# A change to a kernel

A Trainium2 kernel in Tile. Each change is traced through the code before it is run; then its result is given, and at the end why.

## The kernel

This version passes the check below. Lines that stand in the diff are not repeated here, as marked.

~~~python
import math
from contextlib import ExitStack
import concourse.bass as bass
import concourse.tile as tile
from concourse import mybir
from concourse.masks import make_identity
from concourse._compat import with_exitstack
F32 = mybir.dt.float32
I32 = mybir.dt.int32
AF = mybir.ActivationFunctionType
ALU = mybir.AluOpType
AX = mybir.AxisListType
PSUM = bass.MemoryType.PSUM
P = 128
D = 256
NH = 16
HD = 16
BLK = 16
FF = 704
HF = FF // 2
HC = [(0, 128), (128, 128), (256, 96)]
HP = 384
LN_EPS = 1e-5
EXP_BITS = 0x7F800000
MAGIC = 1.5 * 2.0**22
BELOW = 1.0 - 2.0**-21
def blocks(ap, n=BLK):
    return ap.rearrange("p (g e) -> p g e", e=n)
def over_blocks(ap, n=BLK):
    return ap.unsqueeze(2).to_broadcast([ap.shape[0], ap.shape[1], n])
@with_exitstack
def kernel_body(
    ctx: ExitStack,
    tc: tile.TileContext,
    x: bass.AP,
    a_wqT: bass.AP,
    a_wkT: bass.AP,
    a_wvT: bass.AP,
    a_wq: bass.AP,
    a_wk: bass.AP,
    a_bq: bass.AP,
    a_bk: bass.AP,
    a_bv: bass.AP,
    a_mapT: bass.AP,
    b_wqT: bass.AP,
    b_wkT: bass.AP,
    b_wvT: bass.AP,
    b_wwT: bass.AP,
    b_wrT: bass.AP,
    b_woT: bass.AP,
    b_bq: bass.AP,
    b_bk: bass.AP,
    b_bv: bass.AP,
    b_bw: bass.AP,
    b_br: bass.AP,
    b_bo: bass.AP,
    w_gate: bass.AP,
    w_up: bass.AP,
    w_down: bass.AP,
    out: bass.AP,
):
# ... lines 62 to 74 stand in the diff
    def ps_mm(name):
# ... lines 76 to 91 stand in the diff
    def load_wT(dst, src):
        nc.scalar.dma_start(dst, src.rearrange("(c p) n -> p c n", p=P))
    def load_row(dst, src):
        nc.scalar.dma_start(dst, src.unsqueeze(0).to_broadcast([P, src.shape[0]]))
    wgT = one([P, KC, FF], "wgT")
    wuT = one([P, KC, FF], "wuT")
# ... lines 98 to 129 stand in the diff
    def transpose_group(dst, src, name):
        for c in range(KC):
            tp = ps_tp(f"{name}_{c}")
            for s in range(S):
                nc.tensor.transpose(
                    tp[:, s * P : (s + 1) * P], src[:, s, c * P : (c + 1) * P], ident
                )
            nc.scalar.copy(dst[:, c, :], tp)
    def quantize(pool, src, dst, p, n, name, wide=1024):
        g = n // BLK
        amax = pool.tile([P, wide // BLK], F32, tag="amax", name=f"amax_{name}")[:p, :g]
        sc = pool.tile([P, wide // BLK], F32, tag="sc", name=f"sc_{name}")[:p, :g]
        rs = pool.tile([P, wide // BLK], F32, tag="rs", name=f"rs_{name}")[:p, :g]
        a = pool.tile([P, wide], F32, tag="qa", name=f"qa_{name}")[:p, :n]
        m = pool.tile([P, wide], F32, tag="qm", name=f"qm_{name}")[:p, :n]
        nc.vector.tensor_reduce(
            amax, blocks(src), AX.X, ALU.max, apply_absolute_value=True
        )
        nc.vector.tensor_scalar(sc, amax, 1.0 / 6.0, 1e-12, ALU.mult, ALU.max)
        nc.vector.reciprocal(rs, sc)
        nc.vector.scalar_tensor_tensor(
            blocks(a), blocks(src), BELOW, over_blocks(rs), ALU.mult, ALU.mult
        )
        nc.vector.tensor_scalar(
            m.bitcast(I32), a.bitcast(I32), EXP_BITS, None, ALU.bitwise_and
        )
        nc.vector.tensor_scalar(m, m, 1.0, MAGIC, ALU.max, ALU.mult)
        nc.vector.tensor_add(a, a, m)
        nc.vector.tensor_sub(a, a, m)
        scb = over_blocks(sc)
        a = blocks(a)
        if len(dst.shape) == 4:
            a = a.rearrange("p (h g) e -> p h g e", h=dst.shape[1])
            scb = scb.rearrange("p (h g) e -> p h g e", h=dst.shape[1])
        nc.gpsimd.tensor_mul(dst, a, scb)
    def prepare_ffn(pool):
        R = FF // 8
        for w, wT, name in ((w_gate, wgT, "g"), (w_up, wuT, "u")):
            for i in range(4):
                raw = pool.tile([P, FF], F32, tag="wraw", name=f"w{name}{i}")[:R, : 2 * D]
                nc.gpsimd.dma_start(
                    raw.rearrange("p (t k) -> p t k", t=2),
# ... lines 172 to 178 stand in the diff
                        nc.tensor.transpose(
                            tp[:, (2 * c + t) * R : (2 * c + t + 1) * R],
                            wq[:, t * D + c * P : t * D + (c + 1) * P],
                            ident[:R, :R],
                        )
                nc.scalar.copy(
                    wT[:, :, 2 * R * i : 2 * R * (i + 1)],
                    tp[:, : 4 * R].rearrange("p (c n) -> p c n", c=2),
                )
        for i in range(2):
# ... lines 189 to 195 stand in the diff
                    nc.tensor.transpose(
                        tp[:n, c * P : (c + 1) * P],
                        wq[:, h * HF + at : h * HF + at + n],
                        ident,
                    )
                nc.scalar.copy(
                    wdT[:, 3 * h : 3 * h + 2, i * P : (i + 1) * P],
                    tp[:, : 2 * P].rearrange("p (c n) -> p c n", c=2),
                )
                n = HC[2][1]
# ... lines 206 to 222 stand in the diff
            mapT = one([P, KC, P], "mapT", ap1)
            nc.gpsimd.memset(mapT, 0.0)
            for h in range(NH):
                o = (h % 8) * HD
# ... lines 227 to 232 stand in the diff
            load_row(grow[:, :D], a_bq)
            load_row(grow[:, D:], a_bk)
# ... lines 235 to 248 stand in the diff
                        nc.tensor.matmul(
                            gram[c][:, : D + 1 - c * P],
                            xn[:, s, c * P : (c + 1) * P],
# ... lines 252 to 259 stand in the diff
            g01 = one([P, P], "g01", ap1)
            nc.vector.tensor_scalar_mul(g01, gram[0][:, P:D], 2.0)
            g11 = one([P, P], "g11", ap1)
            nc.vector.tensor_copy(g11, gram[1][:, :P])
            sums = one([P, KC], "sums", ap1)
            nc.vector.tensor_scalar_mul(sums[:, 0:1], gram[0][:, D : D + 1], 2.0)
            nc.vector.tensor_scalar_mul(sums[:, 1:2], gram[1][:, P : P + 1], 2.0)
            prod = one([P, KC, 2 * D], "prod", ap1)
            for c in range(KC):
                mm = ps_mm(f"gw{c}")
                if c == 0:
                    nc.tensor.matmul(mm, g00, wqkA[:, 0, :], start=True, stop=True)
                else:
                    nc.tensor.matmul(mm, g01, wqkA[:, 0, :], start=True, stop=False)
                    nc.tensor.matmul(mm, g11, wqkA[:, 1, :], start=False, stop=True)
                nc.vector.scalar_tensor_tensor(
                    prod[:, c, :], grow, sums[:, c : c + 1], mm, ALU.mult, ALU.add
                )
            nc.vector.tensor_mul(prod, prod, wqkA)
            part = one([P, 2], "part", ap1)
            nc.vector.tensor_reduce(
                part, prod.rearrange("p c (t m) -> p t c m", t=2), AX.XY, ALU.add
            )
            tot = ps_mm("tot")
            nc.tensor.matmul(tot[:, 0:2], ones, part, start=True, stop=True)
            nc.vector.tensor_mul(grow, grow, grow)
            ssq = one([P, 2], "ssq", ap1)
            nc.vector.tensor_reduce(
# ... lines 288 to 301 stand in the diff
            )
            bmat = one([P, 4, P], "bmat", ap1)
            nc.vector.tensor_copy(bmat, bcol.unsqueeze(2).to_broadcast([P, 4, P]))
            def fold(dst, lhs):
                for t in range(2):
                    mm = ps_mm(f"fold{t}")
                    for c in range(KC):
                        nc.tensor.matmul(
                            mm[:, c * P : (c + 1) * P],
                            lhs(t, c),
                            mapT[:, c, :],
                            start=True,
                            stop=True,
                        )
                    if t == 0:
                        nc.vector.tensor_scalar_mul(dst, mm[:, :D], rn[:, 0:1])
                    else:
                        nc.vector.scalar_tensor_tensor(
                            dst, mm[:, :D], rn[:, 1:2], dst, ALU.mult, ALU.add
                        )
# ... lines 322 to 563 stand in the diff
    (_A + "Wq", (1, 0)),
    (_A + "Wk", (1, 0)),
    (_A + "Wv", (1, 0)),
    (_A + "Wq", (0, 1)),
    (_A + "Wk", (0, 1)),
    (_A + "bq", (0,)),
    (_A + "bk", (0,)),
    (_A + "bv", (0,)),
    (_A + "weights", (0, 2, 1)),
    (_B + "Wq_w", (1, 0)),
    (_B + "Wk_w", (1, 0)),
    (_B + "Wv_w", (1, 0)),
    (_B + "Ww_w", (1, 0)),
    (_B + "Wr_w", (1, 0)),
    (_B + "Wo_w", (1, 0)),
    (_B + "Wq_b", (0,)),
    (_B + "Wk_b", (0,)),
    (_B + "Wv_b", (0,)),
    (_B + "Ww_b", (0,)),
    (_B + "Wr_b", (0,)),
    (_B + "Wo_b", (0,)),
    (_F + "w_gate", (0, 1)),
    (_F + "w_up", (0, 1)),
    (_F + "w_down", (0, 1)),
]
def kernel(**inputs):
    import numpy as _np
    import concourse.bacc as _bacc
    import concourse.tile as _tile
    from concourse import mybir as _mybir
    from concourse.bass_utils import run_bass_kernel_spmd as _run
    nc = _bacc.Bacc("TRN2", target_bir_lowering=False, num_devices=1)
    arrays, args = {}, []
    for i, (name, axes) in enumerate(_INS):
        a = _np.ascontiguousarray(_np.transpose(_np.asarray(inputs[name]), axes))
        key = f"in_{i}_{name}_dram"
        arrays[key] = a
        args.append(
            nc.dram_tensor(key, a.shape, _mybir.dt.from_np(a.dtype), kind="ExternalInput").ap()
        )
    shape = _np.shape(inputs["L0_attn_a_x"])
    args.append(nc.dram_tensor("out_0_dram", shape, F32, kind="ExternalOutput").ap())
    with _tile.TileContext(nc) as tc:
        kernel_body(tc, *args)
    r = _run(nc, [arrays], core_ids=[0])
    return r.results[0]["out_0_dram"]
~~~

## The check

Each version is built for the chip and then run in the instruction-level simulator with its race detector on. The run must end, and the outputs must be finite and agree with the reference within bounds. A version can fail by a data race, a semaphore race, a deadlock, NaN or inf, wrong values, a read of memory that it has not written, or a refusal by the build. The simulator fills memory that was never written with NaN and refuses most reads of bytes that still belong to an earlier tile. Tile gives a tile its slot at its first write; tiles of one tag take their slots in the order in which the code first writes them, while other ready work may be reordered; a deadlock over slots is found when the kernel is built.

## Change 1, to the kernel above

~~~diff
--- before.py
+++ after.py
@@ -62,13 +62,13 @@
     nc = tc.nc
     S, NB, _ = x.shape
     NJ = NB // P
-    NT = NJ * S
     GT = S * P
-    CH = 4
     KC = D // P
+    NV = D + 2 * NH
     wp = ctx.enter_context(tc.tile_pool(name="w", bufs=1))
-    xp = ctx.enter_context(tc.tile_pool(name="x", bufs=1))
+    xp = ctx.enter_context(tc.tile_pool(name="x", bufs=8))
     small = ctx.enter_context(tc.tile_pool(name="small", bufs=4))
+    fp = ctx.enter_context(tc.tile_pool(name="f", bufs=2))
     ps = ctx.enter_context(tc.tile_pool(name="ps", bufs=2, space=PSUM))
     def one(shape, name, pool=wp, dtype=F32):
         return pool.tile(shape, dtype, tag=name, name=name)
@@ -76,16 +76,19 @@
         return ps.tile([P, 512], F32, tag="mm", name=name, bufs=4)
     def ps_tp(name):
         return ps.tile([P, 512], F32, tag="tp", name=name, bufs=2)
-    def ps_out(name):
-        return ps.tile([P, 512], F32, tag="o", name=name, bufs=2)
+    def ps_side(name):
+        return ps.tile([P, 512], F32, tag="side", name=name, bufs=2)
+    def group_tile(name):
+        return fp.tile([P, S, D], F32, tag="tok", name=name, bufs=4)
+    def turned_tile(name):
+        return fp.tile([P, KC, GT], F32, tag="turned", name=name, bufs=6)
     ident = one([P, P], "ident")
     make_identity(nc, ident)
-    nhalf = one([P, 4 * S], "nhalf")
+    nhalf = one([P, S], "nhalf")
     nc.gpsimd.memset(nhalf, -0.5)
-    xj = []
-    for j in range(NJ):
-        xj.append(one([P, S, D], f"x{j}", xp))
-    def load_x(j):
+    xj = {}
+    def load_x(j, name):
+        xj[j] = xp.tile([P, S, D], F32, tag="x", name=f"{name}{j}")
         nc.sync.dma_start(
             xj[j], x[:, j * P : (j + 1) * P, :].rearrange("s p d -> p s d")
         )
@@ -98,32 +101,45 @@
     wdT = one([P, 6, D], "wdT")
     wvz = one([P, KC, 2 * D], "wvz")
     bvz = one([P, 2 * D], "bvz")
-    stats = [one([P, CH * S, 2], f"stats{c}") for c in range(NJ // CH)]
-    rstds = [one([P, CH * S], f"rstd{c}") for c in range(NJ // CH)]
-    def take_stats(j, s):
-        bn = small.tile([P, 6], F32, tag="bn", name=f"bn_{j}_{s}")
-        nc.vector.bn_stats(bn, xj[j][:, s, :])
-        nc.vector.bn_aggr(stats[j // CH][:, (j % CH) * S + s, :], bn)
-    def take_rstd(c, lo, n):
-        v = small.tile([P, CH * S], F32, tag="vare", name=f"vare_{c}_{lo}")[:, :n]
-        t = small.tile([P, CH * S], F32, tag="newt", name=f"newt_{c}_{lo}")[:, :n]
-        y = rstds[c][:, lo : lo + n]
-        nc.gpsimd.tensor_scalar(
-            v, stats[c][:, lo : lo + n, 1], 1.0, LN_EPS, ALU.mult, ALU.add
-        )
-        nc.gpsimd.tensor_tensor(y, v, nhalf[:, :n], ALU.pow)
+    wqkB = one([P, KC, 2 * D], "wqkB")
+    wvgB = one([P, KC, NV], "wvgB")
+    woB = one([P, KC, D], "woB")
+    bqkB = one([P, 2 * D], "bqkB")
+    bvgB = one([P, NV], "bvgB")
+    boB = one([P, D], "boB")
+    lb = one([P, 1], "lb")
+    hqs = [one([P, 2, HP], f"hq{i}", fp) for i in range(3)]
+    for hq in hqs:
+        nc.gpsimd.memset(hq[:, :, HF:], 0.0)
+    norms = {}
+    def new_norm(key, pool=small, bufs=6):
+        kw = dict(bufs=bufs) if pool is small else {}
+        tag = "" if pool is small else f"{key[0]}{key[1]}"
+        mv = pool.tile([P, S, 2], F32, tag="mv" + tag, name=f"mv_{key[0]}{key[1]}", **kw)
+        rstd = pool.tile([P, S], F32, tag="rstd" + tag, name=f"rstd_{key[0]}{key[1]}", **kw)
+        norms[key] = mv, rstd
+    def take_stats(key, xs, s):
+        bn = small.tile([P, 6], F32, tag="bn", name=f"bn_{key[0]}{key[1]}_{s}")
+        nc.vector.bn_stats(bn, xs)
+        nc.vector.bn_aggr(norms[key][0][:, s, :], bn)
+    def take_rstd(key):
+        mv, y = norms[key]
+        v = small.tile([P, S], F32, tag="vare", name=f"vare_{key[0]}{key[1]}")
+        t = small.tile([P, S], F32, tag="newt", name=f"newt_{key[0]}{key[1]}")
+        nc.gpsimd.tensor_scalar(v, mv[:, :, 1], 1.0, LN_EPS, ALU.mult, ALU.add)
+        nc.gpsimd.tensor_tensor(y, v, nhalf, ALU.pow)
         nc.gpsimd.tensor_mul(t, y, y)
         nc.gpsimd.tensor_mul(t, t, v)
         nc.gpsimd.tensor_scalar(t, t, -0.5, 1.5, ALU.mult, ALU.add)
         nc.gpsimd.tensor_mul(y, y, t)
-    def normalize(dst, j):
+    def normalize(dst, key, j):
+        mv, rstd = norms[key]
         for s in range(S):
-            i = (j % CH) * S + s
             nc.vector.tensor_scalar(
                 dst[:, s, :],
                 xj[j][:, s, :],
-                stats[j // CH][:, i, 0:1],
-                rstds[j // CH][:, i : i + 1],
+                mv[:, s, 0:1],
+                rstd[:, s : s + 1],
                 ALU.subtract,
                 ALU.mult,
             )
@@ -172,7 +188,7 @@
                     w[2 * R * i : 2 * R * (i + 1), :].rearrange("(t p) k -> p t k", p=R),
                 )
                 wq = pool.tile([P, FF], F32, tag="wq", name=f"wq{name}{i}")[:R, : 2 * D]
-                quantize(pool, raw, blocks(wq), R, 2 * D, f"w{name}{i}", FF)
+                quantize(fp, raw, blocks(wq), R, 2 * D, f"w{name}{i}")
                 tp = ps_tp(f"tpw{name}{i}")
                 for c in range(KC):
                     for t in range(2):
@@ -189,7 +205,7 @@
             raw = pool.tile([P, FF], F32, tag="wraw", name=f"wd{i}")
             nc.gpsimd.dma_start(raw, w_down[i * P : (i + 1) * P, :])
             wq = pool.tile([P, FF], F32, tag="wq", name=f"wqd{i}")
-            quantize(pool, raw, blocks(wq), P, FF, f"wd{i}", FF)
+            quantize(fp, raw, blocks(wq), P, FF, f"wd{i}")
             for h in range(2):
                 tp = ps_tp(f"tpwd{i}{h}")
                 for c, (at, n) in enumerate(HC):
@@ -206,17 +222,17 @@
                 nc.scalar.copy(
                     wdT[:n, 3 * h + 2, i * P : (i + 1) * P], tp[:n, 2 * P : 3 * P]
                 )
-    def linear_attention_a():
-        with tc.tile_pool(name="a1", bufs=1) as ap1, tc.tile_pool(name="a2", bufs=2) as ap2:
+    def attention_a_sums():
+        with tc.tile_pool(name="a1", bufs=1) as ap1:
             wqkA = one([P, KC, 2 * D], "wqkA", ap1)
-            load_x(0)
-            load_wT(wqkA[:, :, :D], a_wqT)
-            load_wT(wqkA[:, :, D:], a_wkT)
+            for j in range(NJ):
+                load_x(j, "xa")
+                if j == 0:
+                    load_wT(wqkA[:, :, :D], a_wqT)
+                    load_wT(wqkA[:, :, D:], a_wkT)
             bcol = one([P, 4], "bcol", ap1)
             nc.scalar.dma_start(bcol[:, 0:2], a_bq.rearrange("(c p) -> p c", p=P))
             nc.scalar.dma_start(bcol[:, 2:4], a_bk.rearrange("(c p) -> p c", p=P))
-            for j in range(1, NJ):
-                load_x(j)
             wnat = one([P, 2, KC, D], "wnat", ap1)
             load_wT(wnat[:, 0], a_wq)
             load_wT(wnat[:, 1], a_wk)
@@ -227,6 +243,18 @@
                 nc.gpsimd.dma_start(mapT[o : o + HD, h // 8, o : o + HD], a_mapT[h])
             load_wT(wvz[:, :, :D], a_wvT)
             load_row(bvz[:, :D], a_bv)
+            load_wT(wqkB[:, :, :D], b_wqT)
+            load_wT(wqkB[:, :, D:], b_wkT)
+            load_wT(wvgB[:, :, :D], b_wvT)
+            load_wT(wvgB[:, :, D : D + NH], b_wwT)
+            load_wT(wvgB[:, :, D + NH :], b_wrT)
+            load_wT(woB, b_woT)
+            load_row(bqkB[:, :D], b_bq)
+            load_row(bqkB[:, D:], b_bk)
+            load_row(bvgB[:, :D], b_bv)
+            load_row(bvgB[:, D : D + NH], b_bw)
+            load_row(bvgB[:, D + NH :], b_br)
+            load_row(boB, b_bo)
             ones = one([P, P], "ones", ap1)
             nc.gpsimd.memset(ones, 1.0)
             grow = one([P, 2 * D], "grow", ap1)
@@ -235,14 +263,14 @@
             xna = [one([P, S, D + 1], f"xna{i}", ap1) for i in range(2)]
             for t in xna:
                 nc.gpsimd.memset(t[:, :, D:], 1.0)
-            gram = [ps_out(f"gram{c}") for c in range(KC)]
-            xnT = []
+            gram = [ps_side(f"gram{c}") for c in range(KC)]
             for j in range(NJ):
+                new_norm(("a", j), wp)
                 for s in range(S):
-                    take_stats(j, s)
-                take_rstd(j // CH, (j % CH) * S, S)
+                    take_stats(("a", j), xj[j][:, s, :], s)
+                take_rstd(("a", j))
                 xn = xna[j % 2]
-                normalize(xn[:, :, :D], j)
+                normalize(xn[:, :, :D], ("a", j), j)
                 for s in range(S):
                     edge = dict(start=(j + s == 0), stop=(j == NJ - 1 and s == S - 1))
                     for c in range(KC):
@@ -252,8 +280,6 @@
                             xn[:, s, c * P :],
                             **edge,
                         )
-                xnT.append(one([P, KC, GT], f"xnT{j}", ap1))
-                transpose_group(xnT[j], xn[:, :, :D], f"tpA{j}")
             prepare_ffn(ap1)
             g00 = one([P, P], "g00", ap1)
             nc.vector.tensor_copy(g00, gram[0][:, :P])
@@ -288,14 +314,13 @@
                 ssq, grow.rearrange("p (t m) -> p t m", t=2), AX.X, ALU.add
             )
             nc.vector.scalar_tensor_tensor(
-                ssq, ssq, float(NT * P), tot[:, 0:2], ALU.mult, ALU.add
+                ssq, ssq, float(NJ * S * P), tot[:, 0:2], ALU.mult, ALU.add
             )
             rn = one([P, 2], "rn", ap1)
             nc.scalar.activation(rn, ssq, AF.Sqrt)
             nc.vector.reciprocal(rn, rn)
             nc.vector.tensor_mul(ssq, ssq, rn)
             nc.vector.tensor_mul(ssq, ssq, rn)
-            lb = one([P, 1], "lb", ap1)
             nc.vector.tensor_reduce(lb, ssq, AX.X, ALU.add)
             nc.vector.tensor_scalar(
                 lb, lb, -0.5, -math.log(HD), ALU.mult, ALU.add
@@ -322,242 +347,251 @@
             for e in range(KC):
                 fold(wvz[:, e, D:], lambda t, c: wnat[:, t, c, e * P : (e + 1) * P])
             fold(bvz[:, D:], lambda t, c: bmat[:, 2 * t + c, :])
-            for j in range(NJ):
-                for h in range(S // 2):
-                    vz = ap2.tile([P, 2, 2 * D], F32, tag="vz", name=f"vz{j}_{h}")
-                    for i in range(2):
-                        s = 2 * h + i
-                        mm = ps_mm(f"vzp{j}_{s}")
-                        for c in range(KC):
-                            nc.tensor.matmul(
-                                mm,
-                                xnT[j][:, c, s * P : (s + 1) * P],
-                                wvz[:, c, :],
-                                start=(c == 0),
-                                stop=(c == KC - 1),
-                            )
-                        nc.vector.tensor_add(vz[:, i, :], mm, bvz)
-                    e = ap2.tile([P, 2, D], F32, tag="e", name=f"e{j}_{h}")
-                    nc.scalar.activation(e, vz[:, :, D:], AF.Exp, bias=lb)
-                    st = small.tile([P, 2 * NH], F32, tag="st", name=f"st{j}_{h}")
-                    nc.vector.tensor_reduce(
-                        st, e.rearrange("p i (n m) -> p (i n) m", m=HD), AX.X, ALU.add
+    def attention_a(j):
+        xnT = turned_tile(f"xnT{j}")
+        def begin():
+            load_x(j, "x")
+            xn = group_tile(f"xnA{j}")
+            normalize(xn, ("a", j), j)
+            transpose_group(xnT, xn, f"tpA{j}")
+            new_norm(("f1", j))
+        def half(h):
+            vz = fp.tile([P, 2, 2 * D], F32, tag="vz", name=f"vz{j}_{h}")
+            for i in range(2):
+                s = 2 * h + i
+                mm = ps_side(f"vzp{j}_{s}")
+                for c in range(KC):
+                    nc.tensor.matmul(
+                        mm,
+                        xnT[:, c, s * P : (s + 1) * P],
+                        wvz[:, c, :],
+                        start=(c == 0),
+                        stop=(c == KC - 1),
                     )
-                    rst = small.tile([P, 2 * NH], F32, tag="rst", name=f"rst{j}_{h}")
-                    nc.vector.reciprocal(rst, st)
-                    def by_head(ap):
-                        return ap.rearrange("p i (n m) -> p i n m", m=HD)
-                    def heads(ap):
-                        return over_blocks(ap).rearrange("p (i n) m -> p i n m", i=2)
-                    nc.gpsimd.tensor_mul(by_head(e), by_head(vz[:, :, :D]), heads(st))
-                    nc.gpsimd.tensor_mul(by_head(e), by_head(e), heads(rst))
-                    xs = xj[j][:, 2 * h : 2 * h + 2, :]
-                    nc.vector.tensor_add(xs, xs, e)
-                    for i in range(2):
-                        take_stats(j, 2 * h + i)
-    def ffn(k, last):
-        with tc.tile_pool(name=f"f{k}", bufs=2) as fp:
-            hqs = [one([P, 2, HP], f"hq{k}_{i}", fp) for i in range(3)]
-            for hq in hqs:
-                nc.gpsimd.memset(hq[:, :, HF:], 0.0)
-            xqT, hT = {}, {}
-            def project_in(j):
-                if j % CH == 0:
-                    take_rstd(j // CH, 0, CH * S)
-                xn = fp.tile([P, S, D], F32, tag="xn", name=f"xn{k}_{j}")
-                normalize(xn, j)
-                xq = fp.tile([P, S, D], F32, tag="xq", name=f"xq{k}_{j}")
-                quantize(
-                    fp,
-                    xn.rearrange("p s d -> p (s d)"),
-                    blocks(xq.rearrange("p s d -> p (s d)")),
-                    P,
-                    S * D,
-                    f"x{k}_{j}",
-                )
-                xqT[j] = fp.tile([P, KC, GT], F32, tag="xqT", name=f"xqT{k}_{j}")
-                transpose_group(xqT[j], xq, f"tpF{k}_{j}")
-            def hidden(t):
-                j, s = divmod(t, S)
-                h = fp.tile([P, FF], F32, tag="h", name=f"h{k}_{t}")
-                for half in range(2):
-                    cols = slice(half * HF, (half + 1) * HF)
-                    g = ps_mm(f"g{k}_{t}_{half}")
-                    u = ps_mm(f"u{k}_{t}_{half}")
-                    for c in range(KC):
-                        lhs = xqT[j][:, c, s * P : (s + 1) * P]
-                        edge = dict(start=(c == 0), stop=(c == KC - 1))
-                        nc.tensor.matmul(g[:, :HF], lhs, wgT[:, c, cols], **edge)
-                        nc.tensor.matmul(u[:, :HF], lhs, wuT[:, c, cols], **edge)
-                    sil = fp.tile([P, HF], F32, tag="sil", name=f"sil{k}_{t}_{half}")
-                    nc.scalar.activation(sil, g[:, :HF], AF.Silu)
-                    nc.vector.tensor_mul(h[:, cols], sil, u[:, :HF])
-                hq = hqs[t % 3]
-                quantize(
-                    fp,
-                    h,
-                    hq[:, :, :HF].rearrange("p h (g e) -> p h g e", e=BLK),
-                    P,
-                    FF,
-                    f"h{k}_{t}",
-                )
-            def project_out(t):
-                j, s = divmod(t, S)
-                hq = hqs[t % 3]
-                hqT = fp.tile([P, 6, P], F32, tag="hqT", name=f"hqT{k}_{t}")
-                for half in range(2):
-                    tp = ps_tp(f"tph{k}_{t}_{half}")
-                    for c in range(3):
-                        nc.tensor.transpose(
-                            tp[:, c * P : (c + 1) * P],
-                            hq[:, half, c * P : (c + 1) * P],
-                            ident,
-                        )
-                    nc.scalar.copy(
-                        hqT[:, 3 * half : 3 * half + 3, :],
-                        tp[:, :HP].rearrange("p (c n) -> p c n", c=3),
+                nc.vector.tensor_add(vz[:, i, :], mm, bvz)
+            e = fp.tile([P, 2, D], F32, tag="e", name=f"e{j}_{h}")
+            nc.scalar.activation(e, vz[:, :, D:], AF.Exp, bias=lb)
+            st = small.tile([P, 2 * NH], F32, tag="st", name=f"st{j}_{h}")
+            nc.vector.tensor_reduce(
+                st, e.rearrange("p i (n m) -> p (i n) m", m=HD), AX.X, ALU.add
+            )
+            rst = small.tile([P, 2 * NH], F32, tag="rst", name=f"rst{j}_{h}")
+            nc.vector.reciprocal(rst, st)
+            def by_head(ap):
+                return ap.rearrange("p i (n m) -> p i n m", m=HD)
+            def heads(ap):
+                return over_blocks(ap).rearrange("p (i n) m -> p i n m", i=2)
+            nc.gpsimd.tensor_mul(by_head(e), by_head(vz[:, :, :D]), heads(st))
+            nc.gpsimd.tensor_mul(by_head(e), by_head(e), heads(rst))
+            xs = xj[j][:, 2 * h : 2 * h + 2, :]
+            nc.vector.tensor_add(xs, xs, e)
+            for i in range(2):
+                take_stats(("f1", j), xj[j][:, 2 * h + i, :], 2 * h + i)
+        return [begin, lambda: half(0), lambda: half(1)]
+    xqT = {}
+    def ffn_in(k, j):
+        key = (f"f{k}", j)
+        def begin():
+            take_rstd(key)
+            xn = group_tile(f"xn{k}_{j}")
+            normalize(xn, key, j)
+            xq = group_tile(f"xq{k}_{j}")
+            quantize(
+                fp,
+                xn.rearrange("p s d -> p (s d)"),
+                blocks(xq.rearrange("p s d -> p (s d)")),
+                P,
+                S * D,
+                f"x{k}_{j}",
+            )
+            xqT[key] = turned_tile(f"xqT{k}_{j}")
+            transpose_group(xqT[key], xq, f"tpF{k}_{j}")
+            if k == 1:
+                new_norm(("b", j))
+        return [begin]
+    n_hidden = [0]
+    def ffn(k, j, s):
+        key = (f"f{k}", j)
+        tag = f"{k}_{j}_{s}"
+        hq = hqs[n_hidden[0] % 3]
+        n_hidden[0] += 1
+        h = fp.tile([P, FF], F32, tag="h", name=f"h{tag}")
+        for half in range(2):
+            cols = slice(half * HF, (half + 1) * HF)
+            g = ps_mm(f"g{tag}_{half}")
+            u = ps_mm(f"u{tag}_{half}")
+            for c in range(KC):
+                lhs = xqT[key][:, c, s * P : (s + 1) * P]
+                edge = dict(start=(c == 0), stop=(c == KC - 1))
+                nc.tensor.matmul(g[:, :HF], lhs, wgT[:, c, cols], **edge)
+                nc.tensor.matmul(u[:, :HF], lhs, wuT[:, c, cols], **edge)
+            sil = fp.tile([P, HF], F32, tag="sil", name=f"sil{tag}_{half}")
+            nc.scalar.activation(sil, g[:, :HF], AF.Silu)
+            nc.vector.tensor_mul(h[:, cols], sil, u[:, :HF])
+        quantize(
+            fp,
+            h,
+            hq[:, :, :HF].rearrange("p h (g e) -> p h g e", e=BLK),
+            P,
+            FF,
+            f"h{tag}",
+        )
+        def project_out():
+            hqT = fp.tile([P, 6, P], F32, tag="hqT", name=f"hqT{tag}")
+            for half in range(2):
+                tp = ps_tp(f"tph{tag}_{half}")
+                for c in range(3):
+                    nc.tensor.transpose(
+                        tp[:, c * P : (c + 1) * P],
+                        hq[:, half, c * P : (c + 1) * P],
+                        ident,
                     )
-                o = ps_out(f"o{k}_{t}")
-                for i in range(6):
-                    n = HC[i % 3][1]
+                nc.scalar.copy(
+                    hqT[:, 3 * half : 3 * half + 3, :],
+                    tp[:, :HP].rearrange("p (c n) -> p c n", c=3),
+                )
+            o = ps_side(f"o{tag}")
+            for i in range(6):
+                n = HC[i % 3][1]
+                nc.tensor.matmul(
+                    o[:, :D], hqT[:n, i, :], wdT[:n, i, :], start=(i == 0), stop=(i == 5)
+                )
+            xs = xj[j][:, s, :]
+            nc.vector.tensor_add(xs, xs, o[:, :D])
+            if k == 2:
+                nc.sync.dma_start(out[s, j * P : (j + 1) * P, :], xs)
+            else:
+                take_stats(("b", j), xs, s)
+        return project_out
+    def attention_b(j):
+        key = ("b", j)
+        xT = {}
+        def begin():
+            take_rstd(key)
+            xn = group_tile(f"xnB{j}")
+            normalize(xn, key, j)
+            nc.gpsimd.tensor_add(
+                xj[j], xj[j], boB.unsqueeze(1).to_broadcast([P, S, D])
+            )
+            xT[0] = turned_tile(f"xTB{j}")
+            transpose_group(xT[0], xn, f"tpB{j}")
+            xT["qk"] = bp.tile([P, S, 2 * D], F32, tag="qk", name=f"qk{j}", bufs=1)
+            xT["vg"] = bp.tile([P, S, NV], F32, tag="vg", name=f"vg{j}")
+            new_norm(("f2", j))
+        def project_in(s):
+            a, b = ps_side(f"qkp{j}_{s}"), ps_side(f"vgp{j}_{s}")
+            for m, w in ((a, wqkB), (b[:, :NV], wvgB)):
+                for c in range(KC):
                     nc.tensor.matmul(
-                        o[:, :D], hqT[:n, i, :], wdT[:n, i, :], start=(i == 0), stop=(i == 5)
+                        m,
+                        xT[0][:, c, s * P : (s + 1) * P],
+                        w[:, c, :],
+                        start=(c == 0),
+                        stop=(c == KC - 1),
+                    )
+            nc.vector.tensor_add(xT["qk"][:, s, :], a, bqkB)
+            nc.vector.tensor_add(xT["vg"][:, s, :], b[:, :NV], bvgB)
+        def norms_and_gates():
+            q2 = xT["qk"].rearrange("p s f -> p (s f)")
+            n2 = S * 2 * NH
+            ss = bp.tile([P, n2], F32, tag="ss", name=f"ss{j}")
+            for i in range(2):
+                half = slice(i * S * D, (i + 1) * S * D)
+                sq = bp.tile([P, S * D], F32, tag="pp", name=f"sqB{j}_{i}", bufs=3)
+                nc.scalar.activation(sq, q2[:, half], AF.Square)
+                nc.vector.tensor_reduce(
+                    ss[:, i * n2 // 2 : (i + 1) * n2 // 2], blocks(sq), AX.X, ALU.add
+                )
+            nc.vector.tensor_scalar_max(ss, ss, 1e-24)
+            rn = bp.tile([P, n2], F32, tag="rnB", name=f"rnB{j}")
+            nc.scalar.activation(rn, ss, AF.Sqrt)
+            nc.vector.reciprocal(rn, rn)
+            nc.gpsimd.tensor_mul(blocks(q2), blocks(q2), over_blocks(rn))
+            xT["gate"] = bp.tile([P, S, 2 * NH], F32, tag="gate", name=f"gate{j}")
+            nc.scalar.activation(xT["gate"], xT["vg"][:, :, D:], AF.Sigmoid)
+            xT["sc"] = bp.tile([P, S, S * NH], F32, tag="scB", name=f"scB{j}")
+            xT["ob"] = group_tile(f"ob{j}")
+        def scores(s):
+            qk, sc, gate = xT["qk"], xT["sc"], xT["gate"]
+            pr = bp.tile([P, S, D], F32, tag="pp", name=f"pr{j}_{s}", bufs=3)
+            nc.vector.tensor_mul(
+                pr, qk[:, s : s + 1, :D].to_broadcast([P, S, D]), qk[:, :, D:]
+            )
+            nc.vector.tensor_reduce(
+                sc[:, s, :], pr.rearrange("p s (n e) -> p (s n) e", e=HD), AX.X, ALU.add
+            )
+            scs = sc[:, s, :].rearrange("p (t n) -> p t n", n=NH)
+            nc.gpsimd.tensor_mul(scs, scs, gate[:, :, :NH])
+            nc.gpsimd.tensor_mul(
+                scs, scs, gate[:, s : s + 1, NH:].to_broadcast([P, S, NH])
+            )
+        def mix(s):
+            pv = bp.tile([P, S, D], F32, tag="pp", name=f"pv{j}_{s}", bufs=3)
+            nc.gpsimd.tensor_mul(
+                pv.rearrange("p t (n e) -> p t n e", e=HD),
+                xT["vg"][:, :, :D].rearrange("p t (n e) -> p t n e", e=HD),
+                over_blocks(xT["sc"][:, s, :]).rearrange("p (t n) e -> p t n e", n=NH),
+            )
+            nc.vector.tensor_reduce(
+                xT["ob"][:, s, :], pv.rearrange("p t f -> p f t"), AX.X, ALU.add
+            )
+        def project_out():
+            oT = turned_tile(f"oT{j}")
+            transpose_group(oT, xT["ob"], f"tpO{j}")
+            for s in range(S):
+                o = ps_side(f"oB{j}_{s}")
+                for c in range(KC):
+                    nc.tensor.matmul(
+                        o[:, :D],
+                        oT[:, c, s * P : (s + 1) * P],
+                        woB[:, c, :],
+                        start=(c == 0),
+                        stop=(c == KC - 1),
                     )
                 xs = xj[j][:, s, :]
                 nc.vector.tensor_add(xs, xs, o[:, :D])
-                if last:
-                    nc.sync.dma_start(out[s, j * P : (j + 1) * P, :], xs)
-                else:
-                    take_stats(j, s)
-            project_in(0)
-            for t in range(NT + 1):
-                if t < NT:
-                    hidden(t)
-                if t % S == 1 and t // S + 1 < NJ:
-                    project_in(t // S + 1)
-                if t >= 1:
-                    project_out(t - 1)
-    def linear_attention_b():
-        with tc.tile_pool(name="b", bufs=2) as bp:
-            NV = D + 2 * NH
-            xT, qk, vg, ob = {}, {}, {}, {}
-            def project_in(j):
-                if j % CH == 0:
-                    take_rstd(j // CH, 0, CH * S)
-                xn = bp.tile([P, S, D], F32, tag="xn", name=f"xnB{j}")
-                normalize(xn, j)
-                nc.gpsimd.tensor_add(
-                    xj[j], xj[j], boB.unsqueeze(1).to_broadcast([P, S, D])
-                )
-                xT = bp.tile([P, KC, GT], F32, tag="xT", name=f"xTB{j}")
-                transpose_group(xT, xn, f"tpB{j}")
-                qk[j] = bp.tile([P, S, 2 * D], F32, tag="qk", name=f"qk{j}")
-                vg[j] = bp.tile([P, S, NV], F32, tag="vg", name=f"vg{j}")
-                for s in range(S):
-                    a, b = ps_mm(f"qkp{j}_{s}"), ps_mm(f"vgp{j}_{s}")
-                    for c in range(KC):
-                        lhs = xT[:, c, s * P : (s + 1) * P]
-                        edge = dict(start=(c == 0), stop=(c == KC - 1))
-                        nc.tensor.matmul(a, lhs, wqkB[:, c, :], **edge)
-                        nc.tensor.matmul(b[:, :NV], lhs, wvgB[:, c, :], **edge)
-                    nc.vector.tensor_add(qk[j][:, s, :], a, bqkB)
-                    nc.vector.tensor_add(vg[j][:, s, :], b[:, :NV], bvgB)
-            def attend(j):
-                q2 = qk[j].rearrange("p s f -> p (s f)")
-                n2 = S * 2 * NH
-                ss = bp.tile([P, n2], F32, tag="ss", name=f"ss{j}")
-                for i in range(2):
-                    half = slice(i * S * D, (i + 1) * S * D)
-                    sq = bp.tile([P, S * D], F32, tag="sq", name=f"sqB{j}_{i}")
-                    nc.scalar.activation(sq, q2[:, half], AF.Square)
-                    nc.vector.tensor_reduce(
-                        ss[:, i * n2 // 2 : (i + 1) * n2 // 2], blocks(sq), AX.X, ALU.add
-                    )
-                nc.vector.tensor_scalar_max(ss, ss, 1e-24)
-                rn = bp.tile([P, n2], F32, tag="rnB", name=f"rnB{j}")
-                nc.scalar.activation(rn, ss, AF.Sqrt)
-                nc.vector.reciprocal(rn, rn)
-                nc.gpsimd.tensor_mul(blocks(q2), blocks(q2), over_blocks(rn))
-                gate = bp.tile([P, S, 2 * NH], F32, tag="gate", name=f"gate{j}")
-                nc.scalar.activation(gate, vg[j][:, :, D:], AF.Sigmoid)
-                sc = bp.tile([P, S, S * NH], F32, tag="scB", name=f"scB{j}")
-                for s in range(S):
-                    pr = bp.tile([P, S, D], F32, tag="pr", name=f"pr{j}_{s}")
-                    nc.vector.tensor_mul(
-                        pr,
-                        qk[j][:, s : s + 1, :D].to_broadcast([P, S, D]),
-                        qk[j][:, :, D:],
-                    )
-                    nc.vector.tensor_reduce(
-                        sc[:, s, :],
-                        pr.rearrange("p s (n e) -> p (s n) e", e=HD),
-                        AX.X,
-                        ALU.add,
-                    )
-                for s in range(S):
-                    scs = sc[:, s, :].rearrange("p (t n) -> p t n", n=NH)
-                    nc.gpsimd.tensor_mul(scs, scs, gate[:, :, :NH])
-                    nc.gpsimd.tensor_mul(
-                        scs, scs, gate[:, s : s + 1, NH:].to_broadcast([P, S, NH])
-                    )
-                ob[j] = bp.tile([P, S, D], F32, tag="ob", name=f"ob{j}")
-                for s in range(S):
-                    pv = bp.tile([P, S, D], F32, tag="pv", name=f"pv{j}_{s}")
-                    nc.gpsimd.tensor_mul(
-                        pv.rearrange("p t (n e) -> p t n e", e=HD),
-                        vg[j][:, :, :D].rearrange("p t (n e) -> p t n e", e=HD),
-                        over_blocks(sc[:, s, :]).rearrange("p (t n) e -> p t n e", n=NH),
-                    )
-                    nc.vector.tensor_reduce(
-                        ob[j][:, s, :], pv.rearrange("p t f -> p f t"), AX.X, ALU.add
-                    )
-            def project_out(j):
-                oT = bp.tile([P, KC, GT], F32, tag="oT", name=f"oT{j}")
-                transpose_group(oT, ob[j], f"tpO{j}")
-                for s in range(S):
-                    o = ps_out(f"oB{j}_{s}")
-                    for c in range(KC):
-                        nc.tensor.matmul(
-                            o[:, :D],
-                            oT[:, c, s * P : (s + 1) * P],
-                            woB[:, c, :],
-                            start=(c == 0),
-                            stop=(c == KC - 1),
-                        )
-                    xs = xj[j][:, s, :]
-                    nc.vector.tensor_add(xs, xs, o[:, :D])
-                    take_stats(j, s)
-            project_in(0)
-            for j in range(NJ + 1):
-                if j + 1 < NJ:
-                    project_in(j + 1)
-                if j < NJ:
-                    attend(j)
-                if j >= 1:
-                    project_out(j - 1)
-    linear_attention_a()
-    wb = ctx.enter_context(tc.tile_pool(name="wb", bufs=1))
-    wqkB = one([P, KC, 2 * D], "wqkB", wb)
-    wvgB = one([P, KC, D + 2 * NH], "wvgB", wb)
-    woB = one([P, KC, D], "woB", wb)
-    bqkB = one([P, 2 * D], "bqkB", wb)
-    bvgB = one([P, D + 2 * NH], "bvgB", wb)
-    boB = one([P, D], "boB", wb)
-    load_wT(wqkB[:, :, :D], b_wqT)
-    load_wT(wqkB[:, :, D:], b_wkT)
-    load_wT(wvgB[:, :, :D], b_wvT)
-    load_wT(wvgB[:, :, D : D + NH], b_wwT)
-    load_wT(wvgB[:, :, D + NH :], b_wrT)
-    load_wT(woB, b_woT)
-    load_row(bqkB[:, :D], b_bq)
-    load_row(bqkB[:, D:], b_bk)
-    load_row(bvgB[:, :D], b_bv)
-    load_row(bvgB[:, D : D + NH], b_bw)
-    load_row(bvgB[:, D + NH :], b_br)
-    load_row(boB, b_bo)
-    ffn(1, last=False)
-    linear_attention_b()
-    ffn(2, last=True)
+                take_stats(("f2", j), xs, s)
+        return [
+            begin,
+            *(lambda s=s: project_in(s) for s in range(S)),
+            norms_and_gates,
+            *(lambda s=s: scores(s) for s in range(S)),
+            *(lambda s=s: mix(s) for s in range(S)),
+            project_out,
+        ]
+    pending = []
+    attention_a_sums()
+    bp = ctx.enter_context(tc.tile_pool(name="b", bufs=2))
+    for j in range(-2, NJ + 3):
+        sides = []
+        for stage, i in (
+            (attention_a, j + 2),
+            (lambda i: ffn_in(1, i), j + 1),
+            (lambda i: ffn_in(2, i), j - 2),
+            (attention_b, j - 1),
+        ):
+            if 0 <= i < NJ:
+                sides.append(stage(i))
+        tiles = [
+            (k, i, s)
+            for s in range(S)
+            for k, i in ((1, j), (2, j - 3))
+            if 0 <= i < NJ
+        ]
+        pieces = [
+            (n / len(side), piece) for side in sides for n, piece in enumerate(side)
+        ]
+        pieces.sort(key=lambda p: p[0])
+        for t, tile_of in enumerate(tiles):
+            rest = ffn(*tile_of)
+            if pending:
+                pending.pop()()
+            pending.append(rest)
+            while pieces and pieces[0][0] * len(tiles) <= t:
+                pieces.pop(0)[1]()
+        for _, piece in pieces:
+            piece()
+    pending.pop()()
 _A, _B, _F = "L0_attn_a_", "L0_attn_b_", "L0_ffn_"
 _INS = [
     (_A + "x", (0, 1, 2)),
~~~

### Trace

**Step 1, the hunks in order.**
- Setup: `xp` gets `bufs=8`; a new pool `fp` has `bufs=2`; `nhalf` is `[P, S]`; `ps_out` becomes `ps_side` (tag `side`, 2 bufs); tags `tok` (4) and `turned` (6) are new; `xj` is a dict filled from tag `x`.
- Weights and norms: the B weights, `lb` and three `hq` tiles become persistent. `stats`/`rstds` become per-key `mv`/`rstd`.
- `prepare_ffn`: scratch comes from `fp`, width 1024.
- `attention_a_sums`: the Gram pass and the folds stay; `xnT` is gone.
- Main part: stages become closures interleaved by a loop over `j` from -2 to `NJ + 2`, with one deferred `project_out`.

**Step 2, shapes.** `wide=1024` must hold `S * D`, and only `half(0)` and `half(1)` are called where the old loop ran `S // 2`. Both fit S = 4, so GT = 512 fills one 2 KiB bank. NJ is not printed; it is a multiple of 4 in the old code, and 8 is assumed here. The removed `CH`, `NT` and `ps_out` have no remaining reader in the printed lines; `float(NJ * S * P)` equals the old factor.

**Step 3, PSUM.** Tags `mm` 4, `tp` 2 and `side` 2 give 8 banks. In the sums, `gram` holds both `side` banks until `g11` and `sums` are copied. Does anything else ask for `side` meanwhile? `prepare_ffn` uses `tp`, while `tot`, `gw` and `fold` use `mm`. No. In `attention_b.project_in`, the tiles `a` and `b` are live together, in separate banks, both read before the piece ends. Each accumulation group has its own bank, so no start flag clears another group's bits.

**Step 4, loop by hand, NJ = 8.**
- j = -2: side `attention_a(0)`, no tiles; all its pieces run in the last `for`.
- j = -1: `attention_a(1)`, `ffn_in(1,0)`. The latter reads norm `("f1",0)`, whose four slices were filled by the two halves at j = -2.
- j = 0: tiles `(1,0,s)` use `xqT[("f1",0)]`, created at j = -1. The last `project_out` stays pending.
- j = 1: `ffn(1,1,0)` runs, then the pending `(1,0,3)` writes the last slice of `("b",0)`, and only then does `attention_b(0).begin` call `take_rstd`. The order is right.
- j = 3: eight tiles, `(1,3,s)` and `(2,0,s)` alternating. `("f2",0)` was filled at j = 1 and consumed by `ffn_in(2,0)` at j = 2.
- j = 8: `(2,5,0)` first, then the pending `(2,4,3)`, then `attention_b(7)`. `(1,7,3)` was popped at t = 7 of j = 7.
- j = 10: tiles `(2,7,s)`; the final `pending.pop()()` writes the last output.

Can a closure see a wrong `s`? `lambda s=s:` binds it. Is `bp` bound when called? It is assigned before the loop. Each side's fractions rise and the sort is stable, so stage order is kept.

**Step 5, slots.** A deadlock over slots needs a first write with no free slot. If the code order itself always finds a free slot, the earliest unissued instruction can always go, since one tag's first writes stay in code order.
- `turned`, 6: at t = 0 of j = 3, `xqT1(3)` and `xqT2(0)` are live, then xnT(5), xqT1(4), xqT2(1), xTB(2) make exactly 6. `oT` sits at 14/15; 14/15 × 8 = 7.47 exceeds t = 7, so it comes after all tiles, when xnT, xTB and both old xqT have had their last reader. It fits. Slots come from a free pool, so a strict rotation is not the test.
- `tok`, 4: xn and xq die inside their `begin`; `ob` is first written in `mix(0)` and read last in `project_out`. Peak 3 at most.
- `x`, 8: indices j+2 down to j-3 are six tiles; the pending index j-4 is popped before the reload piece. The `xa` tiles are last read by `normalize` in the sums.
- `mv`, 6: at the start f1(j+1), b(j-1), f2(j-2), then b(j), f1(j+2), f2(j-1). At most six even if none were released; the first three are read by t = 0.
- `rstd` is first written in `take_rstd` and used at once. `qk` with one buffer is written in `project_in(0)` and last read in `scores(3)` of the same iteration. `vg` 2 and `pp` 3 are used within one group.
- `mm`: `g` and `u` need 2 of 4.

**Step 6, `hq`.** Three tiles rotate through `n_hidden`. Tile t's quantize writes `hq[t % 3]`; its reader runs after tile t+1 is coded, and t+3 rewrites it later. Columns 352 to 383 are zeroed once by `nc.gpsimd.memset(hq[:, :, HF:], 0.0)` and `quantize` writes only `:HF`. No unwritten byte is transposed.

**Step 7, space, bytes per partition (S = 4, NJ = 8, small tiles rounded to 32).**
- `wp`: ident 512, nhalf 32, wgT and wuT 11264, wdT 6144, wvz 4096, bvz 2048, wqkB 4096, wvgB 2304, woB 2048, bqkB 2048, bvgB 1152, boB 1024, lb 32, norms 512: 37312.
- `xp`: 8 × 4096 = 32768.
- `small`: bn, vare, newt 384, mv and rstd 384, st and rst 1024: 1792.
- `fp`: tok 16384, turned 24576, hq 18432, amax/sc/rs 1536, qa and qm 16384, vz 8192, e 4096, h 5632, sil 2816, hqT 6144: 104192.
- `bp`: qk 8192, vg 9216, ss 1024, pp 12288, rnB 1024, gate 1024, scB 2048: 34816.

The sum is 210880. The Trainium skill's SBUF page gives 224 KiB less 16 KiB of descriptor scratch, about 208 KiB, or about 212,800 bytes. That leaves about 1,900 bytes. NJ = 16 would add 512 and still fit. `a1` comes to about 33.5 KB, is closed before `bp` opens, and is smaller than it.

**Step 8, values and reads.** Are second-pass norms `("a", j)` still there? They live in `wp` under tags of their own, such as `mva0`, so they outlast the reload. The reload gives raw x, and `xs + e` is added to raw x as before. `attention_b.begin` normalizes before it adds `boB`, as the old code did. `lb` is written by the reduce in the sums and read as the `Exp` bias from `wp`. The B weights are loaded in the sums before any reader. `nhalf` matches `[P, S]`.

**Step 9, engines.** GpSimd operands are all SBUF: `v`, `mv`, `scs`, `pv`, `xj`. PSUM is read by Vector and Scalar only. The output DMA and the x loads share the sync queue; an x slot reused by a later load must await the output DMA, a tracked reader of that tile. The Trainium skill's DMA page warns that queue order is not completion, but that wait is on completion.

**Step 10, weighing.** No fault was found. The narrowest points are the space total, about 1,900 bytes under the limit at NJ = 8, and `turned` at exactly six live tiles. The riskiest new access is `attention_b.begin` reading `("b", j)`; `if pending: pending.pop()()` ahead of the pieces closes it. The forecast is a pass, with the build's space check the main remaining risk.

Verdict before the run: it passes the check (chance of passing: 83 in 100).

### Result

The version passed the check. It also gave the right result on a Trainium2 chip.

## Why change 1 passed

A near version read memory that it had not written, or went out of bounds:

~~~text
RuntimeError: Attempt to read data for sbuf tensor mv_b0_1164 (id: 286) accessed memory that's partially uninitialized
~~~

From that version to this one:

~~~diff
--- before.py
+++ after.py
@@ -585,9 +585,9 @@
         for t, tile_of in enumerate(tiles):
             rest = ffn(*tile_of)
-            while pieces and pieces[0][0] * len(tiles) <= t:
-                pieces.pop(0)[1]()
             if pending:
                 pending.pop()()
             pending.append(rest)
+            while pieces and pieces[0][0] * len(tiles) <= t:
+                pieces.pop(0)[1]()
         for _, piece in pieces:
             piece()
~~~

The place most likely to break is `attention_b`'s `begin`, whose `take_rstd(key)` reads `mv[:, :, 1]` for all S slices. Each slice is written by `take_stats(("b", j), xs, s)` inside an FFN tile's deferred `project_out`.

The last tile of group 0, `(1, 0, 3)` with S inferred as 4, is still pending when j = 1 starts. There `ffn(1, 1, 0)` is emitted, then `if pending: pending.pop()()` writes slice 3, and only then does the `while pieces` loop call `attention_b(0)`'s `begin`. Tile therefore sees the write before the read and orders the two.

The near version ran the pieces before the pop. Its `begin` was emitted with slice 3 unwritten, and the message names that tile: `mv_b0_1164`, "partially uninitialized". The differing lines only swap that order, so the cause is well pinned.

The deciding rule comes from the code and the message: a dependency follows the order in which the code emits accesses, so a write emitted after a read cannot feed it. The simulator pass and the chip run both support the order here. What the near version would do on a chip is not run.

The trace in hindsight. Step 4 decided it: "then the pending `(1,0,3)` writes the last slice of `("b",0)`", which is the order that the near version breaks.

Step 3 is false in "Each accumulation group has its own bank". `fold` puts KC = 2 groups in one `mm` tile, at `mm[:, c * P : (c + 1) * P]`. It is harmless because each group is a single matmul with `start=True, stop=True`, on its own columns.

The sums in step 7 recount to 210880 bytes at NJ = 8, with about 1,900 spare. S = 4 is inferred and NJ = 8 only assumed, since the input shapes are not printed. The pass settles that the space check and the slots, six `turned` tiles among them, hold for the real shapes.

To carry over. When a software pipeline defers a stage's last piece into the next iteration, check for each consumer of a whole group that the deferred write of the final slice is emitted before the consumer's first read.
